# A change to a kernel

A Trainium2 kernel in raw Bass. Each change is traced through the code before it is run; then its result is given, and at the end why.

## The inputs

From the reference program:

~~~python
kernel_name = 'mk_adaln_d2_jaxref_r8_93f8ba'
~~~

The reference program's inputs, by name, type and shape:

~~~text
L0_attn_x: float32 [8, 512, 128]
L0_attn_Wq: float32 [128, 128]
L0_attn_bq: float32 [128]
L0_attn_Wk: float32 [128, 8]
L0_attn_bk: float32 [8]
L0_attn_Wv: float32 [128, 8]
L0_attn_bv: float32 [8]
L0_attn_Wo: float32 [128, 128]
L0_attn_bo: float32 [128]
L0_ffn_wg: float32 [128, 8]
L0_ffn_w1: float32 [8, 128, 512]
L0_ffn_b1: float32 [8, 512]
L0_ffn_w2: float32 [8, 512, 128]
L0_ffn_b2: float32 [8, 128]
L0_c: float32 [8, 128]
L0_wmod: float32 [128, 768]
L1_attn_qkv_w: float32 [384, 128]
L1_attn_temperature: float32 [16, 1, 1]
L1_attn_proj_w: float32 [128, 128]
L1_attn_proj_b: float32 [128]
L1_ffn_wqkv: float32 [2, 128, 1536]
L1_ffn_q_scale: float32 [2, 64]
L1_ffn_k_scale: float32 [2, 64]
L1_ffn_wo: float32 [2, 512, 128]
L1_ffn_ln_g: float32 [2, 128]
L1_ffn_ln_b: float32 [2, 128]
L1_ffn_w1: float32 [2, 128, 682]
L1_ffn_b1: float32 [2, 682]
L1_ffn_w2: float32 [2, 341, 128]
L1_ffn_b2: float32 [2, 128]
L1_c: float32 [8, 128]
L1_wmod: float32 [128, 768]
~~~

## The kernel

This version passes the check below. Parts that the changes do not touch are left out, as marked.

~~~python
import math
from contextlib import ExitStack, contextmanager
import numpy as np
import concourse.bass as bass
from concourse import mybir
F32 = mybir.dt.float32
BF16 = mybir.dt.bfloat16
I32 = mybir.dt.int32
ALU = mybir.AluOpType
ACT = mybir.ActivationFunctionType
AX = mybir.AxisListType
P = 128
B, N, C = 8, 512, 128
NT = B * N
H, D = 16, 8
# ... lines 16 to 24 left out
E, F = 8, 512
CAP = NT * 5 // 4 // E
PAIRS, HD = 4, 64
# ... lines 28 to 34 left out
class Program:
    def __init__(self, nc, ctx, ins):
        self.nc, self.ctx, self.ins, self.sems = nc, ctx, ins, {}
# ... lines 38 to 40 left out
    def sb(self, name, shape, dt=F32):
        self.count += 1
        return self.held[-1].enter_context(self.nc.sbuf_tensor(f"{name}_sb{self.count}", shape, dt))
# ... lines 44 to 49 left out
    def sem(self, name):
        if name not in self.sems:
            self.sems[name] = self.ctx.enter_context(self.nc.semaphore(name))
        return self.sems[name]
    def dram(self, name, shape, dt=F32):
        return self.nc.dram_tensor(name, shape, dt, kind="Internal").ap()
def setup(g):
    nc, ins = g.nc, g.ins
    g.pair = [g.ctx.enter_context(nc.psum_tensor(f"banks{i}", [P, 2, 512], F32)) for i in range(4)]
    g.bank = [g.pair[i // 2][:, i % 2, :] for i in range(8)]
    g.ident = g.sb("ident", [P, P])
# ... lines 61 to 69 left out
    ld, prod = g.sem("setup_loaded"), g.sem("mod_products")
    v, ex = g.sem("setup_vector"), g.sem("exp_of_c")
    with nc.Block() as block:
        @block.sync
        def _(sp):
            for dst, src in ((g.ident[:, :], ins["ident"]), (g.mean_w[:, :], ins["mean_w"]),
                             (g.maskf[:, :, :], ins["masks"]),
                             (cT[:, :, :], ins["cT"]), (wmod[:, :, :], ins["wmod"])):
                sp.dma_start(dst, src).then_inc(ld, 16)
        @block.scalar
        def _(act):
            act.wait_ge(ld, 80)
            act.activation(sil[:, :, :], cT[:, :, :], ACT.Exp, scale=-1.0).then_inc(ex, 1)
        @block.tensor
        def _(pe):
            pe.wait_ge(ld, 80)
            pe.wait_ge(v, 5)
            for layer in range(2):
                for j in range(6):
                    at = 16 * j + 8 * layer
                    mm = pe.matmul(g.bank[0][:, at:at + B], wmod[:, layer, j * C:(j + 1) * C],
                                   sil[:, layer, :], start=(layer + j == 0), stop=True, skip_group_check=True)
            mm.then_inc(prod, 1)
# ... lines 93 to 118 left out
def setup_projection(g):
# ... lines 120 to 147 left out
    g.ns = {n: g.sem("n_" + n) for n in (
        "x_loaded0", "x_loaded1", "mean", "xc", "sq", "var", "veps", "rstd", "spread", "rstd_psum", "xh", "h")}
    g.ps = {n: g.sem("p_" + n) for n in (
# ... lines 151 to 155 left out
        def _(sp):
            for dst, src in ((g.wq[:, :, :, :], g.ins["wqkv"]), (g.pcol[:, 0:5], g.ins["pcol"]),
                             (g.rope[:, :, :], g.ins["rope"]), (g.bv[:, :], g.ins["bv"])):
                sp.dma_start(dst, src).then_inc(s["setup"], 16)
        @block.gpsimd
        def _(pool):
            pool.memset(g.ones_w[:, :], 1.0)
            pool.memset(g.minus_half[:, :], -0.5).then_inc(s["part3"], 2)
            pool.memset(g.vpad[:, :, :, :], 0.0).then_inc(s["v_padded"], 1)
            pool.wait_ge(s["v_padded"], 1)
            pool.memset(g.vpad[:, :, :, D:2 * D], 1.0)
        @block.vector
        def _(dve):
            dve.wait_ge(s["setup"], 64)
            dve.reciprocal(g.pcol[:, 5:6], g.pcol[:, 4:5]).then_inc(s["setup_dve"], 1)
            dve.wait_ge(s["setup_dve"], 1)
            dve.tensor_scalar(g.pcol[:, 5:6], g.pcol[:, 5:6], 1.0 / D, None, ALU.mult)
# ... lines 173 to 201 left out
        mm = pe.matmul(g.bank[1][:, c:c + 1], g.sq[:, c * P:(c + 1) * P], g.mean_w[:, 0:1],
                       start=True, stop=True, skip_group_check=True)
    mm.then_inc(s["var"], 1)
def norm_epsilon(g, dve, m):
# ... lines 206 to 208 left out
    dve.tensor_scalar(g.nvar[:, :], g.bank[1][:, 0:CH], LN_EPS, None, ALU.add).then_inc(s["veps"], 1)
# ... lines 210 to 224 left out
        mm = pe.matmul(g.bank[1][:, c * P:(c + 1) * P], g.nspread[:, c, :], g.ident[:, :],
                       start=True, stop=True, skip_group_check=True)
    mm.then_inc(s["rstd_psum"], 1)
def norm_finish(g, dve, m, slot, scale, shift, col, readers):
# ... lines 229 to 233 left out
    for sem, value in readers:
        dve.wait_ge(sem, value)
# ... lines 236 to 238 left out
def project(g, layer, x):
# ... lines 240 to 244 left out
    with nc.Block() as block:
        @block.sync
        def _(sp):
            def batch(it, slot, last):
                if not isinstance(it, int):
                    sp.wait_ge(g.ns["xc"], it + (base + 1))
                    norm_load(g, sp, it + (base + 2), slot, x[it + (2 - lo)])
                sp.wait_ge(s["v_stored"], it * 17 + 1)
                sp.dma_start(g.v_dram[it].rearrange("c p m -> p c m"),
                             g.vpad[:, :, :, :].rearrange("p c h w -> p c (h w)")).then_inc(s["v_stored"], 16)
                for w in range(2):
                    sp.wait_ge(s["part3"], it * 2 + w + 3)
                    for part in range(PARTS):
                        sp.dma_start(g.qk_dram[it, w, :, part].rearrange("u d h n -> u (d h) n"),
                                     g.parts[:, w, part, :]).then_inc(s["parts_stored"], 16)
            for slot in range(2):
                norm_load(g, sp, lo + base + slot, slot, x[slot])
            paired(sp, lo, hi, batch)
            sp.wait_ge(s["parts_stored"], hi * 2 * PARTS * 16)
            sp.wait_ge(s["v_stored"], hi * 17)
# ... lines 265 to 380 left out
        def _(dve):
            def rotate(it, w, slot):
                dve.wait_ge(s["qk_psum"], it * 4 + 2 * w + 1)
                dve.wait_ge(s["rot"], it * 2)
                dve.scalar_tensor_tensor(out=g.ra[:, w, :], in0=g.bank[2 + 2 * w][:, :],
                                         scalar=g.pcol[:, 2 * w:2 * w + 1], in1=g.rope[:, 0, :],
                                         op0=ALU.add, op1=ALU.mult).then_inc(s["ra"], 1)
                dve.wait_ge(s["qk_psum"], it * 4 + 2 * w + 2)
                dve.scalar_tensor_tensor(out=g.rb[:, w, :], in0=g.bank[3 + 2 * w][:, :],
                                         scalar=g.pcol[:, 2 * w + 1:2 * w + 2], in1=g.rope[:, 1, :],
                                         op0=ALU.add, op1=ALU.mult).then_inc(s["rb"], 1)
# ... lines 392 to 394 left out
                dve.tensor_tensor(g.qk[:, 2 * slot + w, :], g.ra[:, w, :], g.rb[:, w, :], ALU.add).then_inc(s["rot"], 1)
# ... lines 396 to 461 left out
def setup_attention(g):
# ... lines 463 to 483 left out
    g.as_ = {n: g.sem("a_" + n) for n in (
# ... lines 485 to 487 left out
    g.loaded = [g.sem(f"a_loaded{i}") for i in range(UNITS)]
    g.attention_setups += 1
    n_setup = g.attention_setups
    with nc.Block() as block:
        @block.sync
        def _(sp):
            sp.dma_start(g.wo[:, :, :], g.ins["wo"]).then_inc(g.as_["setup"], 16)
            sp.dma_start(g.bo[:, :], g.ins["bo"]).then_inc(g.as_["setup"], 16)
            sp.wait_ge(g.as_["setup"], 32 * n_setup)
        @block.gpsimd
        def _(pool):
            pool.memset(g.K[64:RM, :, :, :], 1.0).then_inc(g.as_["ones_set"], 1)
            pool.wait_ge(g.as_["ones_set"], n_setup)
            pool.memset(g.zero[:, :], 0.0).then_inc(g.as_["zero_set"], 1)
            pool.wait_ge(g.as_["zero_set"], n_setup)
def attend(g, layer, x, x_out):
# ... lines 504 to 522 left out
    with nc.Block() as block:
        @block.sync
        def _(sp):
            def load(i, u, wait_pv=None):
# ... lines 527 to 560 left out
            def batch(i, first, last):
                for q in range(UNITS):
# ... lines 563 to 568 left out
                    if not (first and q == 0):
                        keep(i, q - 1)
                    u = m_unit(q, first, last)
                    if u is not None:
                        move_max(i, u)
                    if q == 0 and not first:
                        pack(i)
                    if q == 3:
                        if not first:
                            store(i)
                        sp.dma_start(g.xres[:, :], x[i - lo]).then_inc(s["x_loaded"], 16)
            for u in range(3):
                load(lo, u)
# ... lines 582 to 589 left out
        def _(pe):
# ... lines 591 to 616 left out
            def b_tile(i, q, k, h):
# ... lines 618 to 624 left out
                elif ring == 0 and (not isinstance(i, int) or i):
# ... lines 626 to 646 left out
            def batch(i, first, last):
                for q in range(UNITS):
                    u, m = a_unit(q, last), m_unit(q, first, last)
                    for k in range(CH):
                        for h in range(UH):
# ... lines 652 to 658 left out
                            elif h == 3 and not (first and q == 0):
                                pv(i, q - 1, CH - 1)
                            if (q, k, h) == (2, 0, 2) and not first:
# ... lines 662 to 671 left out
        def _(act):
            def exp(i, q, k, h):
# ... lines 674 to 676 left out
                if h == 0 and (q or not isinstance(i, int) or i):
# ... lines 678 to 689 left out
            def batch(i, first, last):
                for q in range(UNITS):
                    m = m_unit(q, first, last)
                    for k in range(CH):
                        for h in range(UH):
                            exp(i, q, k, h)
                            if (k, h) == (1, 1) and not (first and q == 0):
# ... lines 697 to 704 left out
        def _(pool):
            def split_max(i, u):
# ... lines 707 to 710 left out
                pool.tensor_tensor(g.mcols[:, :, 0, :], m, g.zero[:, 0:per].rearrange("p (k h) -> p k h", h=UH),
                                   ALU.add).then_inc(s["mpart1"], 1)
# ... lines 713 to 715 left out
                pool.tensor_tensor(g.mcols[:, :, 1, :], g.mres[:, :, :],
                                   g.zero[:, 0:per].rearrange("p (k h) -> p k h", h=UH), ALU.add).then_inc(s["mpart2"], 1)
# ... lines 718 to 720 left out
            def mask_future(i, q, k):
# ... lines 722 to 725 left out
                pool.tensor_tensor(g.seen[:, 0:1], g.zero[:, 0:1], g.zero[:, 0:1], ALU.add)
# ... lines 727 to 733 left out
            def residual(i):
# ... lines 735 to 737 left out
                pool.tensor_tensor(g.xnew[:, :], g.ytmp[:, :], g.xres[:, :], ALU.add).then_inc(s["xnew"], 1)
            def batch(i, first, last):
                for q in range(UNITS):
                    m = m_unit(q, first, last)
                    if m is not None:
                        split_max(i, m)
                    for k in range(CH):
                        if (q, k) == (1, 3) and not first:
# ... lines 746 to 748 left out
                        if (q, k) == (2, 2) and not first:
# ... lines 750 to 756 left out
        def _(dve):
# ... lines 758 to 771 left out
            def output(i):
                gate = g.mod[:, 2, bass.ds(i - 1, 1)] if not isinstance(i, int) else g.mod[:, 2, i - 1:i]
                dve.wait_ge(s["yacc"], i)
                dve.wait_ge(s["xnew"], i - 1)
                dve.tensor_scalar(g.ytmp[:, :], MB[:, :], g.bo[:, layer:layer + 1], gate, ALU.add, ALU.mult)\
                   .then_inc(s["ytmp"], 1)
            def batch(i, first, last):
                for q in range(UNITS):
                    u = a_unit(q, last)
                    for k in range(CH):
                        for h in range(UH):
                            if u is not None:
                                maxima(i, u, k, h)
                            if (q, k, h) == (2, 0, 3) and not first:
                                output(i)
                            if q == 1 and k < 2 and h % 2 == 1 and not first:
# ... lines 788 to 796 left out
def setup_experts(g):
    nc = g.nc
    g.wg = g.sb("wg", [P, E])
    g.route_c = g.sb("route_c", [P, P + 3 * E])
    g.htok = g.sb("htok", [P, NT // P, C])
    g.logits = g.sb("logits", [P, NT // P, E])
# ... lines 803 to 805 left out
    g.gs = {n: g.sem("g_" + n) for n in (
        "setup", "x_loaded", "sq", "turned", "htok", "lpsum", "logits",
        "vec", "counts", "zeros", "zeroed", "scattered", "picked", "pturned", "pscaled", "x2", "x2_stored")}
    s = g.gs
    with nc.Block() as block:
        @block.gpsimd
        def _(pool):
            pool.memset(g.htok[:, :, :], 0.0).then_inc(s["zeros"], 1)
        @block.sync
        def _(sp):
            sp.wait_ge(s["zeros"], 1)
            rows = g.slots.rearrange("(p r) c -> p r c", p=P)
            n = NT // P
            sp.dma_start(rows[:, 0:n, :], g.htok[:, :, :]).then_inc(s["zeroed"], 16)
            sp.dma_start(rows[:, n:, :], g.htok[:, 0:E * CAP // P - n, :]).then_inc(s["zeroed"], 16)
            sp.wait_ge(s["zeroed"], 32)
def gate(g, x):
    nc, s = g.nc, g.gs
    base = B
    with nc.Block() as block:
        @block.sync
        def _(sp):
            def batch(it, slot, last):
                if not isinstance(it, int):
                    sp.wait_ge(g.ns["xc"], it + (base + 1))
                    norm_load(g, sp, it + (base + 2), slot, x[it + 2])
            sp.dma_start(g.wg[:, :], g.ins["wg"]).then_inc(s["setup"], 16)
            sp.dma_start(g.route_c[:, :], g.ins["route_c"]).then_inc(s["setup"], 16)
            for slot in range(2):
                norm_load(g, sp, base + slot, slot, x[slot])
            paired(sp, 0, B, batch)
        @block.tensor
        def _(pe):
            def batch(it, slot, last):
# ... lines 840 to 846 left out
                for c in range(CH):
                    mm = pe.transpose(g.bank[2][:, c * P:(c + 1) * P], g.h[:, c * P:(c + 1) * P], g.ident[:, :])
                mm.then_inc(s["turned"], 1)
                pe.wait_ge(s["logits"], it)
                for c in range(CH):
                    mm = pe.matmul(g.bank[3][:, c * E:(c + 1) * E], g.h[:, c * P:(c + 1) * P], g.wg[:, :],
# ... lines 853 to 859 left out
        def _(act):
            def batch(it, slot, last):
                if not last:
                    norm_square(g, act, it + (base + 1), slot ^ 1)
            norm_square(g, act, base, 0)
            paired(act, 0, B, batch)
        @block.gpsimd
        def _(pool):
            def batch(it, slot, last):
                norm_power(g, pool, it + base)
            paired(pool, 0, B, batch)
        @block.vector
        def _(dve):
            def chunks(tile, it):
                return tile[:, it * CH:(it + 1) * CH, :] if isinstance(it, int) else tile[:, bass.ds(it * CH, CH), :]
            def batch(it, slot, last):
                norm_repeat(g, dve, it + base)
                if not last:
                    norm_center(g, dve, it + (base + 1), slot ^ 1)
                norm_finish(g, dve, it + base, slot, 4, 3, it, [(s["lpsum"], it)])
                if not last:
                    norm_epsilon(g, dve, it + (base + 1))
                dve.wait_ge(s["turned"], it + 1)
                dve.tensor_scalar(chunks(g.htok, it), g.bank[2][:, :].rearrange("p (c n) -> p c n", c=CH),
                                  1.0, None, ALU.mult).then_inc(s["htok"], 1)
                dve.wait_ge(s["lpsum"], it + 1)
                dve.tensor_scalar(chunks(g.logits, it), g.bank[3][:, 0:CH * E].rearrange("p (c n) -> p c n", c=CH),
                                  1.0, None, ALU.mult).then_inc(s["logits"], 1)
            norm_center(g, dve, base, 0)
            norm_epsilon(g, dve, base)
            paired(dve, 0, B, batch)
def route(g):
    nc, s = g.nc, g.gs
    T = NT // P
    big = g.xc[:, 0:T * E].rearrange("p (t e) -> p t e", e=E)
    ex = g.sq[:, 0:T * E].rearrange("p (t e) -> p t e", e=E)
    hot = g.std[:, 0:T * E].rearrange("p (t e) -> p t e", e=E)
    cum = g.xh[:, 0:T * E].rearrange("p (t e) -> p t e", e=E)
    r = g.rstd[:, 0:10 * T].rearrange("p (n t) -> p n t", n=10)
    top, den, pick, pos, keep, slot = (r[:, n, :] for n in range(6))
    tri, rev = g.route_c[:, 0:P], g.route_c[:, P:P + E]
    base, ones = g.route_c[:, P + E:P + 2 * E], g.ones_w[:, 0:T]
    def wide(col):
        return col.unsqueeze(2).broadcast_to([P, T, E])
    def rows(c):
        return c.unsqueeze(1).broadcast_to([P, T, E])
    with nc.Block() as block:
        @block.vector
        def _(dve):
# ... lines 909 to 926 left out
            step(dve.tensor_copy(big, g.bank[5][:, 0:T * E].rearrange("p (t e) -> p t e", e=E)))
            for e in range(E):
                scan = dve.tensor_tensor_scan(ex[:, :, e], ones, big[:, :, e], 0.0, ALU.mult, ALU.add)
                step(scan)
            step(dve.tensor_tensor(ex, ex, big, ALU.subtract))
            step(dve.tensor_tensor(cum, ex, g.bank[4][:, 0:T * E].rearrange("p (t e) -> p t e", e=E), ALU.add))
            step(dve.tensor_tensor(big, cum, hot, ALU.mult))
            step(dve.reduce_sum(pos, big, AX.X))
            step(dve.tensor_scalar(keep, pos, float(CAP), None, ALU.is_le))
# ... lines 936 to 938 left out
            step(dve.scalar_tensor_tensor(out=slot, in0=slot, scalar=-1.0, in1=pos, op0=ALU.add, op1=ALU.add))
            step(dve.tensor_tensor(slot, slot, keep, ALU.mult))
            step(dve.tensor_copy(g.slot_out[:, :], slot))
            step(dve.tensor_scalar(keep, keep, -float(E * CAP), float(E * CAP), ALU.mult, ALU.add))
            step(dve.tensor_tensor(slot, slot, keep, ALU.add))
            step(dve.tensor_copy(g.slot_in[:, :], slot))
            g.route_steps = n
        @block.scalar
        def _(act):
            act.wait_ge(s["vec"], 2)
            act.activation(ex, big, ACT.Exp).then_inc(s["sq"], 1)
        @block.tensor
        def _(pe):
            pe.wait_ge(s["vec"], 10)
            flat = g.std[:, 0:T * E]
            pe.matmul(g.bank[4][:, 0:T * E], tri, flat, start=True, stop=True)
            pe.matmul(g.bank[5][:, 0:T * E], g.ones_w[:, :], flat, start=True, stop=True).then_inc(s["counts"], 1)
    with nc.Block() as block:
        @block.gpsimd
        def _(pool):
            for t in range(T):
                pool.indirect_dma_start(g.slots, bass.IndirectOffsetOnAxis(ap=g.slot_in[:, t:t + 1], axis=0),
# ... lines 961 to 1058 stand in the diff
    with nc.Block() as block:
        @block.gpsimd
        def _(pool):
            for it in range(B):
                if it >= 2:
                    pool.wait_ge(s["picked"], it - 1)
                for t in range(it * CH, (it + 1) * CH):
                    pool.indirect_dma_start(g.htok[:, t, :], None, g.answers,
                                            bass.IndirectOffsetOnAxis(ap=g.slot_out[:, t:t + 1], axis=0))\
                        .then_inc(gathered[it % 2], 16)
        @block.sync
        def _(sp):
            def batch(it, slot, last):
                sp.wait_ge(s["x2"], it)
                sp.dma_start(g.x_in[:, :], x1[it]).then_inc(s["x_loaded"], 16)
                sp.wait_ge(s["x2"], it + 1)
                sp.dma_start(x2[it], g.xh[:, :]).then_inc(s["x2_stored"], 16)
            paired(sp, 0, B, batch)
            sp.wait_ge(s["x2_stored"], B * 16)
        @block.vector
        def _(dve):
            def batch(it, slot, last):
                at, col = slice(it * CH, (it + 1) * CH), slice(it, it + 1)
                if not isinstance(it, int):
                    at, col = bass.ds(it * CH, CH), bass.ds(it, 1)
                dve.wait_ge(gathered[slot], it * (8 * CH) + 8 * CH * (2 - slot))
                dve.wait_ge(s["pturned"], it)
                dve.tensor_tensor(g.xc[:, :].rearrange("p (c n) -> p c n", c=CH), g.htok[:, at, :],
                                  g.gate_w[:, at].unsqueeze(2).broadcast_to([P, CH, C]), ALU.mult)\
# ... lines 1088 to 1090 left out
                dve.tensor_scalar(g.sq[:, :], g.bank[2][:, :], g.mod[:, 5, col], None, ALU.mult)\
# ... lines 1092 to 1095 left out
                dve.tensor_tensor(g.xh[:, :], g.sq[:, :], g.x_in[:, :], ALU.add).then_inc(s["x2"], 1)
            paired(dve, 0, B, batch)
        @block.tensor
        def _(pe):
            with pe.Fori(0, B) as it:
                pe.wait_ge(s["picked"], it + 1)
                pe.wait_ge(s["pscaled"], it)
                for c in range(CH):
                    mm = pe.transpose(g.bank[2][:, c * P:(c + 1) * P], g.xc[:, c * P:(c + 1) * P], g.ident[:, :])
                mm.then_inc(s["pturned"], 1)
def setup_local(g):
    nc = g.nc
    g.lw = g.sb("lw", [P, 2, 3 * INNER])
    g.lwo = g.sb("lwo", [P, 2, PAIRS, C])
    g.lw1 = g.sb("lw1", [P, 2, 2 * HID])
    g.lw2 = g.sb("lw2", [P, 2, HC, C])
# ... lines 1112 to 1114 left out
    g.turn = g.sb("l_turn", [P, 2, 2, 2, CH, HD])
# ... lines 1116 to 1118 left out
    g.xs = g.sb("l_xs", [P, N])
# ... lines 1120 to 1155 left out
    g.ls = {n: g.sem("l_" + n) for n in (
        "setup", "xr_loaded", "xf_loaded", "proj", "sq", "ss", "clip", "inv", "t1", "t2", "tsum", "kn",
        "qk_turned", "qk", "v_psum", "v", "scores", "max", "nbias", "exp", "rsum", "pnorm",
        "turned", "pt", "pv", "o", "wo", "x1", "s2", "mean", "xc", "sq2", "var", "veps", "rstd", "spread", "rstd_psum",
        "xh", "h", "gate_psum", "gate", "gelu", "value_psum", "hidden", "y2", "x2", "final", "stored")}
    g.v_shifted = [g.sem(f"l_v_shifted{c}") for c in range(CH)]
    g.xs_loaded = [g.sem(f"l_xs_loaded{c}") for c in range(CH)]
    s = g.ls
    with nc.Block() as block:
        @block.sync
        def _(sp):
            for dst, src in ((g.lw[:, :, :], g.ins["lw"]), (g.lwo[:, :, :, :], g.ins["lwo"]),
                             (g.lw1[:, :, :], g.ins["lw1"]), (g.lw2[:, :, :, :], g.ins["lw2"]),
                             (g.lcol[:, :, :], g.ins["lcol"]), (g.xpos[:, :, :, :], g.ins["xpos"]),
                             (g.lqk[:, :, :, :], g.ins["lqk"]), (g.bandf[:, :, :], g.ins["band"])):
                sp.dma_start(dst, src).then_inc(s["setup"], 16)
            sp.wait_ge(s["setup"], 8 * 16)
        @block.vector
        def _(dve):
            dve.memset(g.minus_half[:, :, :], -0.5)
            dve.memset(g.graw[:, :, :], 0.0)
            dve.wait_ge(s["setup"], 8 * 16)
            dve.tensor_copy(g.band[:, :, :, :], g.bandf[:, :, :].unsqueeze(2).broadcast_to([P, 2, PAIRS, P]))
            for layer in range(2):
                for w in range(2):
                    dve.tensor_tensor(
                        g.turn[:, layer, w, :, :, :], g.xpos[:, 2 * w:2 * w + 2, :, :],
                        g.lqk[:, layer, 2 * w:2 * w + 2, :].unsqueeze(2).broadcast_to([P, 2, CH, HD]), ALU.mult)
        @block.gpsimd
        def _(pool):
            pool.memset(g.kr[:, :, 0:W], 0.0)
            pool.memset(g.vs[:, 0, :], 0.0)
            pool.memset(g.xs[:, :], 0.0)
            pool.memset(g.s2[:, :], 0.0)
def local_input(g, x, h_out):
    nc, stored = g.nc, g.sem("h_stored")
    base = 3 * B
    with nc.Block() as block:
        @block.sync
        def _(sp):
            def batch(it, slot, last):
                if not isinstance(it, int):
                    sp.wait_ge(g.ns["xc"], it + (base + 1))
                    norm_load(g, sp, it + (base + 2), slot, x[it + 2])
                sp.wait_ge(g.ns["h"], it + (base + 1))
                sp.dma_start(h_out[it], g.h[:, :]).then_inc(stored, 16)
            for slot in range(2):
                norm_load(g, sp, base + slot, slot, x[slot])
            paired(sp, 0, B, batch)
            sp.wait_ge(stored, B * 16)
        @block.tensor
        def _(pe):
            def batch(it, slot, last):
                if not last:
                    norm_mean(g, pe, it + (base + 1), slot ^ 1)
                norm_spread(g, pe, it + base)
                if not last:
                    norm_variance(g, pe, it + (base + 1))
            norm_mean(g, pe, base, 0)
            norm_variance(g, pe, base)
            paired(pe, 0, B, batch)
        @block.scalar
        def _(act):
            def batch(it, slot, last):
                if not last:
                    norm_square(g, act, it + (base + 1), slot ^ 1)
            norm_square(g, act, base, 0)
            paired(act, 0, B, batch)
        @block.gpsimd
        def _(pool):
            def batch(it, slot, last):
                norm_power(g, pool, it + base)
            paired(pool, 0, B, batch)
        @block.vector
        def _(dve):
            def batch(it, slot, last):
                norm_repeat(g, dve, it + base)
                if not last:
                    norm_center(g, dve, it + (base + 1), slot ^ 1)
                norm_finish(g, dve, it + base, slot, 4, 3, it + B, [(stored, it * 16)])
                if not last:
                    norm_epsilon(g, dve, it + (base + 1))
            norm_center(g, dve, base, 0)
            norm_epsilon(g, dve, base)
            paired(dve, 0, B, batch)
def local_layers(g, x_in, x_mid, x_out, x3):
# ... lines 1242 to 1245 left out
    col = lambda layer, n: g.lcol[:, layer, n:n + 1]
    def after(it, per, n):
        return it * per + n if not isinstance(it, int) else max(it * per + n, 0)
    def passes(engine, batch, drain):
        batch(0, 0, 0, 0, 0, False)
        batch(1, 0, 0, 0, 1, False)
        with engine.Fori(2, B - 1) as it:
# ... lines 1253 to 1256 left out
        with engine.Fori(B + 2, 2 * B - 1) as it:
# ... lines 1258 to 1260 left out
    def layer_of(it, new):
        return (0 if it < B else 1) if isinstance(it, int) else new
    def layer_at(it, a, new):
        return layer_of(it, new) if a < CH else new
    with nc.Block() as block:
        @block.sync
        def _(sp):
            def source(b, layer):
                return x_in[b] if layer == 0 else x_mid[b - B]
            def load_xs(b, c, layer):
                if layer == 1:
                    sp.wait_ge(s["stored"], (b - (B - 1)) * 16)
                x, at = source(b, layer), c * P
                lower = 1 if c == 0 else at
                sp.dma_start(g.xs[0:C // 2, at:at + P], x[0:C // 2, at:at + P]).then_inc(g.xs_loaded[c], 16)
                sp.dma_start(g.xs[C // 2:C, lower:at + P], x[C // 2:C, lower - 1:at + P - 1])\
# ... lines 1277 to 1281 left out
            def store(it, layer):
                if layer == 1:
                    sp.wait_ge(s["final"], it - B)
                    sp.dma_start(x_out[it - (1 + B)], g.xo[:, :]).then_inc(s["stored"], 16)
                else:
                    sp.wait_ge(s["x2"], it)
                    sp.dma_start(x_mid[it - 1], g.xo[:, :]).then_inc(s["stored"], 16)
# ... lines 1289 to 1314 left out
            sp.wait_ge(s["stored"], hi * 16)
        @block.tensor
        def _(pe):
            def project(it, a, layer):
# ... lines 1319 to 1322 left out
                if a > 2 or not isinstance(it, int) or it:
                    pe.wait_ge(s["v"], it * CH + a - 2)
                for w in range(2):
                    mm = pe.matmul(QK[:, w, :], g.xs[:, c * P:(c + 1) * P], g.lw[:, layer, w * INNER:(w + 1) * INNER],
                                   start=True, stop=True)
                mm.then_inc(s["proj"], 1)
            def values(it, a, layer, projected):
# ... lines 1330 to 1332 left out
                pe.matmul(VB[:, :], g.xs[:, c * P:(c + 1) * P], g.lw[:, layer, 2 * INNER:3 * INNER],
                          start=True, stop=True).then_inc(s["v_psum"], 1)
            def turn_item(it, a, w):
# ... lines 1336 to 1342 left out
                for p in range(PAIRS):
                    mm = pe.transpose(XB[:, p * P:(p + 1) * P],
                                      src[:, 2 * p:2 * p + 2, :].rearrange("p h d -> p (h d)"), g.ident[:, :])
# ... lines 1346 to 1361 left out
            def turn(it, t, e):
                pe.wait_ge(s["pnorm"], it * 2 * CH + 2 * t + e + 1)
                pe.wait_ge(s["pt"], it * 2 * CH + 2 * t + e)
                for p in range(PAIRS):
                    mm = pe.transpose(TB[:, p * P:(p + 1) * P], g.pn[:, t % 2, e, p, :], g.ident[:, :])
                mm.then_inc(s["turned"], 1)
# ... lines 1368 to 1398 left out
            def spread(it):
                pe.wait_ge(s["spread"], it)
                for c in range(CH):
                    mm = pe.transpose(YB[:, c * P:(c + 1) * P], g.cspread[:, c, :], g.ident[:, :])
# ... lines 1403 to 1409 left out
            def value(it, j, layer):
                w, at = min(P, HID - j * P), j * P
                pe.wait_ge(s["gate"], it * HC)
                pe.wait_ge(s["hidden"], (it - 1) * HC + j)
                pe.matmul(YB[0:w, :], g.lw1[:, layer, at:at + w], g.lh[:, :], start=True, stop=True)\
                  .then_inc(s["value_psum"], 1)
            def narrow(it, layer):
                pe.wait_ge(s["hidden"], it * HC)
                for j in range(HC):
                    w = min(P, HID - j * P)
                    mm = pe.matmul(YB[:, :], g.lw2[0:w, layer, j, :], g.hm[0:w, j, :], start=(j == 0),
                                   stop=(j == HC - 1), skip_group_check=True)
                mm.then_inc(s["y2"], 1)
            def batch(it, new, old, older, age, last):
                for t in range(CH):
                    earlier = age or t
                    ahead = not last or t < 2
                    if earlier:
                        turn(it, t - 1, 0)
# ... lines 1429 to 1439 left out
                    if earlier:
                        turn(it, t - 1, 1)
                    if not last or t < 3:
                        turn_item(it, t + 1, 0)
                    if t == 0 and age > 1:
                        narrow(it - 1, older)
# ... lines 1446 to 1462 left out
            def drain(it, old):
                turn(it, -1, 0)
                turn(it, -1, 1)
                narrow(it - 1, old)
# ... lines 1467 to 1475 left out
                narrow(it, old)
# ... lines 1477 to 1482 left out
        def _(act):
# ... lines 1484 to 1494 left out
            def exps(it, t, e):
                act.wait_ge(s["nbias"], it * CH + t + 1)
                act.wait_ge(s["pnorm"], after(it, 2 * CH, 2 * t + e - 3))
                for p in range(PAIRS):
                    head = 2 * p + e
                    last = act.activation(g.pe_[:, t % 2, e, p, :], SB[:, e, p * P:(p + 1) * P], ACT.Exp,
                                          bias=g.lnb[:, t % 2, e, p:p + 1], scale=g.linv[:, t, 0, head:head + 1],
                                          accum_out=g.lsm[:, t % 2, e, p:p + 1])
                last.then_inc(s["exp"], 1)
            def copy_pt(it, t, e):
                act.wait_ge(s["turned"], it * 2 * CH + 2 * t + e + 1)
# ... lines 1506 to 1518 left out
            def gelu(it):
                act.wait_ge(s["gate"], it * HC)
                act.wait_ge(s["hidden"], (it - 1) * HC)
# ... lines 1522 to 1555 left out
        def _(pool):
            def add_turned(it, a):
# ... lines 1558 to 1562 left out
                pool.tensor_tensor(g.lts[:, :, :, :], g.lt1[:, :, :, :], g.lt2[:, :, :, :], ALU.add)\
# ... lines 1564 to 1570 left out
            def normalise(it, t, e):
# ... lines 1572 to 1574 left out
                pool.wait_ge(s["turned"], after(it, 2 * CH, m - 3))
# ... lines 1576 to 1600 left out
        def _(dve):
            def table(a, layer, k, d, n):
                return g.turn[:, layer, :, k, a % CH, d].unsqueeze(2).broadcast_to([P, 2, NH, n])
# ... lines 1604 to 1652 left out
            def residual(it):
# ... lines 1654 to 1657 left out
                dve.tensor_tensor(g.s2[0:C // 2, :], g.xr[0:C // 2, :], YB[0:C // 2, :], ALU.add)\
                   .then_inc(s["s2"], 1)
                dve.tensor_tensor(g.s2[C // 2:C, 1:N], g.xr[C // 2:C, 0:N - 1], YB[C // 2:C, 0:N - 1], ALU.add)\
                   .then_inc(s["s2"], 1)
                dve.tensor_tensor(g.x1l[:, :], g.xr[:, :], YB[:, :], ALU.add).then_inc(s["x1"], 1)
# ... lines 1663 to 1666 left out
            def epsilon(it):
                dve.wait_ge(s["var"], it)
                dve.wait_ge(s["rstd"], it - 1)
                dve.tensor_scalar(g.cvar[:, :], YB[:, 0:CH], LN_EPS, None, ALU.add).then_inc(s["veps"], 1)
# ... lines 1671 to 1675 left out
            def finish_norm(it, layer):
# ... lines 1677 to 1681 left out
                dve.tensor_scalar(g.lh[:, :], g.cxh[:, :], col(layer, 0), col(layer, 1), ALU.mult, ALU.add)\
                   .then_inc(s["h"], 1)
            def gate(it, j, layer):
# ... lines 1685 to 1687 left out
                dve.tensor_scalar(g.graw[0:w, j, :], YB[0:w, :], g.lcol[0:w, layer, at:at + 1], None, ALU.add)\
                   .then_inc(s["gate"], 1)
            def hidden(it, j, layer):
# ... lines 1691 to 1694 left out
                dve.scalar_tensor_tensor(out=g.hm[0:w, j, :], in0=YB[0:w, :],
                                         scalar=g.lcol[0:w, layer, 3 + j:4 + j], in1=g.gl[0:w, j, :],
                                         op0=ALU.add, op1=ALU.mult).then_inc(s["hidden"], 1)
            def output(it, layer):
                x2 = g.xo if layer == 0 else g.x2l
                dve.wait_ge(s["y2"], it)
                dve.wait_ge(s["stored"], (it - 1) * 16)
                dve.scalar_tensor_tensor(out=x2[:, :], in0=YB[:, :], scalar=col(layer, 2), in1=g.x1l[:, :],
                                         op0=ALU.add, op1=ALU.add).then_inc(s["x2"], 1)
                if layer == 1:
                    at = it - 1
                    scale = g.mod[:, 5, bass.ds(at, 1)] if not isinstance(at, int) else g.mod[:, 5, at:at + 1]
                    dve.wait_ge(s["x2"], it)
                    dve.wait_ge(s["xf_loaded"], (it - B) * 16)
                    dve.scalar_tensor_tensor(out=g.xo[:, :], in0=x2[:, :], scalar=scale, in1=g.xf[:, :],
                                             op0=ALU.mult, op1=ALU.add).then_inc(s["final"], 1)
            def batch(it, new, old, older, age, last):
                for t in range(CH):
# ... lines 1713 to 1715 left out
                    if t == 0 and age > 1:
                        hidden(it - 1, 2, older)
# ... lines 1718 to 1722 left out
                    if t == 3 and age:
                        hidden(it, 0, old)
# ... lines 1725 to 1730 left out
                    if t == 3 and age:
                        hidden(it, 1, old)
# ... lines 1733 to 1749 left out
            def drain(it, old):
                hidden(it - 1, 2, old)
# ... lines 1752 to 1759 left out
                for j in range(HC):
                    hidden(it, j, old)
# ... lines 1762 to 1766 left out
            rotate(0, 1, 0)
            over_norm(0, 0)
            passes(dve, batch, drain)
def build(nc, ins, out):
    with ExitStack() as ctx:
        g = Program(nc, ctx, ins)
        g.qk_dram = g.dram("qk_dram", [2 * B, 2, UNITS, PARTS, D, UH, N], BF16)
        g.v_dram = g.dram("v_dram", [2 * B, CH, P, H * VW])
        g.o_dram = g.dram("o_dram", [2 * B * UNITS, P, N])
        x1, x2, x3, hx, hy = (g.dram(n, [B, P, N]) for n in ("x1", "x2", "x3", "hx", "hy"))
        g.slots = g.dram("slots", [E * CAP, C])
        g.answers = g.dram("answers", [E * CAP, C])
        g.slots_by_expert = g.slots.rearrange("(e s p) c -> e p s c", e=E, p=P)
        g.answers_by_expert = g.answers.rearrange("(e s p) c -> e p s c", e=E, p=P)
        setup(g)
        with g.memory():
            setup_projection(g)
            with g.memory():
                setup_attention(g)
                project(g, 0, ins["xT"])
                attend(g, 0, ins["xT"], x1)
# ... lines 1788 to 1795 stand in the diff
                setup_attention(g)
                project(g, 1, x2)
                attend(g, 1, x2, x3)
            local_input(g, x3, hx)
        with g.memory():
            setup_local(g)
            local_layers(g, hx, hy, out, x3)
def heads_to_partitions(w):
    lead = w.shape[:-1]
    return np.ascontiguousarray(
        np.moveaxis(w.reshape(*lead, UNITS, UH, D), -1, -2).reshape(*lead, C))
def constants():
    i = np.arange(P)
    later = (i[None, :] > i[:, None])
    masks = np.stack([np.where(later, NEG, 0.0), np.where(later.T, NEG, 0.0)], 1).astype(np.float32)
    pos = np.arange(N, dtype=np.float32)
    freqs = (1.0 / np.float32(10000.0) ** (np.arange(0, D, 2, dtype=np.float32) / np.float32(D))).astype(np.float32)
    ang = (pos[:, None] * freqs[None, :]).astype(np.float32)
    cos, sin = np.cos(ang).T, np.sin(ang).T
    c8, s8 = np.concatenate([cos, -cos]), np.concatenate([sin, sin])
    rope = np.stack([heads_to_partitions(np.tile(t, (H, 1)).T).T for t in (c8, s8)], 1).astype(np.float32)
    tri = (i[:, None] <= i[None, :]).astype(np.float32)
    e = np.arange(E, dtype=np.float32)
    route_c = np.concatenate([tri, np.tile(np.concatenate([E - e, e * CAP, np.ones(E)]), (P, 1))], 1)
    half = np.arange(0, HD, 2, dtype=np.float32)
    f = 1.0 / np.float32(10000.0) ** (half / np.float32(HD))
# ... lines 1822 to 1824 left out
    xs = ((half + np.float32(0.4 * HD)) / np.float32(1.4 * HD))[None, :] ** power[:, None]
    xs = np.concatenate([xs, xs], -1)
    sign = np.concatenate([-np.ones(HD // 2), np.ones(HD // 2)])
    xs_q = xs * QK_SCALE
    tables = [np.cos(ang) * xs_q, np.sin(ang) * sign * xs_q, np.cos(ang) / xs, np.sin(ang) * sign / xs]
# ... lines 1830 to 1834 left out
    return {"route_c": route_c.astype(np.float32), "xpos": np.ascontiguousarray(xpos),
            "band": band.astype(np.float32),
            "ident": np.eye(P, dtype=np.float32), "mean_w": np.full((P, P), 1.0 / C, np.float32),
            "masks": masks, "rope": np.ascontiguousarray(rope)}
def layouts(a):
    h2p = heads_to_partitions
    turn = np.r_[D // 2:D, 0:D // 2]
    def turned(w):
        return w.reshape(*w.shape[:-1], H, D)[..., turn].reshape(w.shape)
# ... lines 1844 to 1847 left out
    zero = np.zeros((C, C), np.float32)
    w1 = a["L1_attn_qkv_w"].T
    wqkv = np.stack([
        np.stack([h2p(wq), h2p(turned(wq)), h2p(wk), h2p(turned(wk)), wv, zero], 1),
        np.stack([h2p(w1[:, 0:C]), h2p(w1[:, C:2 * C]), w1[:, 2 * C:3 * C], zero, zero, zero], 1)], 1)
    temp = np.repeat(a["L1_attn_temperature"].reshape(H), D)
    pcol = np.stack([h2p(bq), h2p(turned(bq)), h2p(bk), h2p(turned(bk)), h2p(temp)], 1)
# ... lines 1855 to 1866 left out
    lw2 = np.zeros((P, 2, HC, C), np.float32)
# ... lines 1868 to 1870 left out
    return {
        "wg": a["L0_ffn_wg"], "ew1": a["L0_ffn_w1"],
        "ew2": a["L0_ffn_w2"].reshape(E, F // P, P, C).transpose(0, 2, 1, 3),
        "eb1": a["L0_ffn_b1"].reshape(E, F // P, P).transpose(0, 2, 1),
        "eb2": np.repeat(a["L0_ffn_b2"][:, None, :], P, 1),
        "lw": a["L1_ffn_wqkv"].transpose(1, 0, 2),
        "lqk": np.tile(np.stack([qs, qs[:, turn_l], ks, ks[:, turn_l]], 1), (P, 1, 1, 1)),
        "lwo": a["L1_ffn_wo"].reshape(2, PAIRS, P, C).transpose(2, 0, 1, 3),
        "lw1": a["L1_ffn_w1"].transpose(1, 0, 2), "lw2": lw2, "lcol": lcol,
        "xT": a["L0_attn_x"].transpose(0, 2, 1),
# ... lines 1881 to 1886 left out
def kernel(**inputs):
# ... lines 1888 to 1892 left out
    ins = {k[3:]: nc.dram_tensor(k, v.shape, mybir.dt.from_np(v.dtype), kind="ExternalInput").ap()
           for k, v in arrays.items()}
    out = nc.dram_tensor("out_0", (B, C, N), F32, kind="ExternalOutput").ap()
    build(nc, ins, out)
    r = run_bass_kernel_spmd(nc, [arrays], core_ids=[0])
    return np.ascontiguousarray(r.results[0]["out_0"].transpose(0, 2, 1))
~~~

## The check

Each version is built for the chip and then run in the instruction-level simulator with its race detector on. The run must end, and the outputs must be finite and agree with the reference within bounds. A version can fail by a data race, a semaphore race, a deadlock, NaN or inf, wrong values, a read of memory that it has not written, or a refusal by the build. The simulator fills memory that was never written with NaN and refuses most reads of bytes that still belong to an earlier tile. The race detector takes semaphore waits and drains, with what follows from them, as order. Queue order serves between TensorE's matmuls and transposes, except in the row-tile case below; on another engine it does not order a compute instruction's write after an earlier compute instruction's read, whatever the distance. It also counts as data races, when nothing orders them, two engines on one PSUM bank and 32-partition quadrant, reads included; two matmuls from different row tiles of one tiling mode into one bank and quadrant; and two Pool instructions in which different Q7 cores both read or both write the same 16 partitions, the cores being counted from each operand's start partition. A wait on an engine's compute instruction covers its earlier compute instructions. Most reads of SBUF or PSUM bytes last written under another tensor's name are refused, padding included.

## Change 1, to the kernel above

~~~diff
--- before.py
+++ after.py
@@ -961,98 +961,134 @@
                                         g.htok[:, t, :], None, bounds_check=E * CAP - 1, oob_is_err=False)\
                     .then_inc(s["scattered"], 16)
             pool.wait_ge(s["scattered"], 16 * T)
+        @block.sync
+        def _(sp):
+            for e in range(2):
+                load_weights(g, sp, e, e)
 def setup_expert_loop(g):
     g.ew1 = g.sb("ew1", [P, 2, F])
     g.ew2 = g.sb("ew2", [P, 2, F])
     g.eb1 = g.sb("eb1", [P, 2, F // P])
     g.eb2 = g.sb("eb2", [P, 2, C])
-    g.eh = g.sb("eh", [P, F // P, CAP])
-    g.exT = g.sb("exT", [P, CAP])
+    g.eh = g.sb("eh", [P, 2, F // P, CAP])
+    g.exT = g.sb("exT", [P, 2, CAP])
     g.es = {n: g.sem("e_" + n) for n in ("turned", "xT", "hidden", "relu", "answer", "biased", "stored")}
     g.eload = [g.sem(f"e_loaded{i}") for i in range(2)]
+    g.ewload = [g.sem(f"e_weights{i}") for i in range(2)]
+def load_weights(g, sp, e, par):
+    sp.dma_start(g.ew1[:, par, :], g.ins["ew1"][e]).then_inc(g.ewload[par], 16)
+    sp.dma_start(g.ew2[:, par, :].rearrange("p (f c) -> p f c", c=C), g.ins["ew2"][e]).then_inc(g.ewload[par], 16)
+    sp.dma_start(g.eb1[:, par, :], g.ins["eb1"][e]).then_inc(g.ewload[par], 16)
+    sp.dma_start(g.eb2[:, par, :], g.ins["eb2"][e]).then_inc(g.ewload[par], 16)
 def experts(g):
     nc, s = g.nc, g.es
-    ST = CAP // P
+    ST, FT = CAP // P, F // P
     HALF = CAP // 2
     xs = [g.qk[:, :, :], g.ra[:, :, :]]
     ys = [g.rb[:, :, :], g.res[:, :, :]]
     def tile(t):
         return t.rearrange("p a n -> p (a n)")[:, 0:CAP].rearrange("p (s c) -> p s c", c=C)
+    def pairs(engine, two):
+        two(0, True, False)
+        with engine.Fori(1, E // 2 - 1) as i:
+            two(i, False, False)
+        two(E // 2 - 1, False, True)
     with nc.Block() as block:
         @block.sync
         def _(sp):
-            def load(e, par):
-                sp.dma_start(g.ew1[:, par, :], g.ins["ew1"][e]).then_inc(g.eload[par], 16)
-                sp.dma_start(g.ew2[:, par, :].rearrange("p (f c) -> p f c", c=C), g.ins["ew2"][e])\
-                  .then_inc(g.eload[par], 16)
-                sp.dma_start(g.eb1[:, par, :], g.ins["eb1"][e]).then_inc(g.eload[par], 16)
-                sp.dma_start(g.eb2[:, par, :], g.ins["eb2"][e]).then_inc(g.eload[par], 16)
+            def load_slots(e, par):
                 sp.dma_start(tile(xs[par]), g.slots_by_expert[e]).then_inc(g.eload[par], 16)
-            def two(i, last):
+            def two(i, first, last):
                 for par in range(2):
-                    if par == 0:
-                        sp.wait_ge(s["answer"], i * 2 * ST)
-                        load(i * 2 + 1, 1)
-                    sp.wait_ge(s["biased"], (i * 2 + par + 1) * ST)
-                    sp.dma_start(g.answers_by_expert[i * 2 + par], tile(ys[par])).then_inc(s["stored"], 16)
-                    if par == 0 and not last:
-                        load(i * 2 + 2, 0)
-            load(0, 0)
-            with sp.Fori(0, E // 2 - 1) as i:
-                two(i, False)
-            two(E // 2 - 1, True)
+                    e = i * 2 + par
+                    if not (last and par):
+                        if not (first and par == 0):
+                            sp.wait_ge(s["answer"], e * ST)
+                            load_weights(g, sp, e + 1, par ^ 1)
+                            load_slots(e + 1, par ^ 1)
+                    sp.wait_ge(s["biased"], (e + 1) * ST)
+                    sp.dma_start(g.answers_by_expert[e], tile(ys[par])).then_inc(s["stored"], 16)
+            for e in range(2):
+                load_slots(e, e)
+            pairs(sp, two)
             sp.wait_ge(s["stored"], 16 * E)
         @block.tensor
         def _(pe):
-            with pe.Fori(0, E // 2) as i:
+            def turn(e, par, nth):
+                pe.wait_ge(g.eload[par], nth * 16 + 16)
+                pe.wait_ge(s["xT"], e * 2)
+                for t in range(ST):
+                    bank, col = (g.bank[0], t * P) if t < 4 else (g.bank[1], 0)
+                    mm = pe.transpose(bank[:, col:col + P], tile(xs[par])[:, t, :], g.ident[:, :])
+                mm.then_inc(s["turned"], 1)
+            def widen(e, par, nth):
+                pe.wait_ge(g.ewload[par], nth * 64 + 64)
+                pe.wait_ge(s["xT"], e * 2 + 2)
+                for f in range(FT):
+                    for half in range(2):
+                        n = f * 2 + half
+                        if not (isinstance(e, int) and e * 8 + n < 4):
+                            pe.wait_ge(s["relu"], e * 8 + n - 3)
+                        pe.matmul(g.bank[2 + n % 4][:, 0:HALF], g.ew1[:, par, f * P:(f + 1) * P],
+                                  g.exT[:, par, half * HALF:(half + 1) * HALF], start=True, stop=True)\
+                          .then_inc(s["hidden"], 1)
+            def narrow(e, par):
+                pe.wait_ge(s["relu"], e * 8 + 8)
+                for t in range(ST):
+                    if not (isinstance(e, int) and e * ST + t < 2):
+                        pe.wait_ge(s["biased"], e * ST + t - 1)
+                    bank = g.bank[6 + t % 2]
+                    for f in range(FT):
+                        mm = pe.matmul(bank[:, 0:C], g.eh[:, par, f, t * P:(t + 1) * P],
+                                       g.ew2[:, par, f * C:(f + 1) * C], start=(f == 0), stop=(f == FT - 1))
+                    mm.then_inc(s["answer"], 1)
+            def two(i, first, last):
                 for par in range(2):
-                    pe.wait_ge(g.eload[par], i * 80 + 80)
-                    pe.wait_ge(s["xT"], (i * 2 + par) * 2)
-                    for t in range(ST):
-                        bank, col = (g.bank[0], t * P) if t < 4 else (g.bank[1], 0)
-                        mm = pe.transpose(bank[:, col:col + P], tile(xs[par])[:, t, :], g.ident[:, :])
-                    mm.then_inc(s["turned"], 1)
-                    pe.wait_ge(s["xT"], (i * 2 + par) * 2 + 2)
-                    for f in range(F // P):
+                    e = i * 2 + par
+                    widen(e, par, i)
+                    if not (last and par):
+                        turn(e + 1, par ^ 1, i + par)
+                    narrow(e, par)
+            turn(0, 0, 0)
+            pairs(pe, two)
+        @block.scalar
+        def _(act):
+            def two(i, first, last):
+                for par in range(2):
+                    e = i * 2 + par
+                    if not first:
+                        act.wait_ge(s["answer"], (e - 1) * ST)
+                    for f in range(FT):
                         for half in range(2):
                             n = f * 2 + half
-                            pe.wait_ge(s["relu"], (i * 2 + par) * 8 + n - 3) if n >= 4 else None
-                            pe.matmul(g.bank[2 + n % 4][:, 0:HALF], g.ew1[:, par, f * P:(f + 1) * P],
-                                      g.exT[:, half * HALF:(half + 1) * HALF], start=True, stop=True)\
-                              .then_inc(s["hidden"], 1)
-                    pe.wait_ge(s["relu"], (i * 2 + par) * 8 + 8)
-                    for t in range(ST):
-                        if t >= 2:
-                            pe.wait_ge(s["biased"], (i * 2 + par) * ST + t - 1)
-                        for f in range(F // P):
-                            mm = pe.matmul(g.bank[6 + t % 2][:, 0:C], g.eh[:, f, t * P:(t + 1) * P],
-                                           g.ew2[:, par, f * C:(f + 1) * C], start=(f == 0), stop=(f == F // P - 1))
-                        mm.then_inc(s["answer"], 1)
-                    pe.wait_ge(s["biased"], (i * 2 + par + 1) * ST)
-        @block.scalar
-        def _(act):
-            with act.Fori(0, E // 2) as i:
-                for par in range(2):
-                    act.wait_ge(s["answer"], (i * 2 + par) * ST)
-                    for f in range(F // P):
-                        for half in range(2):
-                            n = f * 2 + half
-                            act.wait_ge(s["hidden"], (i * 2 + par) * 8 + n + 1)
-                            act.activation(g.eh[:, f, half * HALF:(half + 1) * HALF], g.bank[2 + n % 4][:, 0:HALF],
-                                           ACT.Relu, bias=g.eb1[:, par, f:f + 1]).then_inc(s["relu"], 1)
+                            act.wait_ge(s["hidden"], e * 8 + n + 1)
+                            act.activation(g.eh[:, par, f, half * HALF:(half + 1) * HALF],
+                                           g.bank[2 + n % 4][:, 0:HALF], ACT.Relu, bias=g.eb1[:, par, f:f + 1])\
+                               .then_inc(s["relu"], 1)
+            pairs(act, two)
         @block.vector
         def _(dve):
-            with dve.Fori(0, E // 2) as i:
+            def copy_turned(e, par):
+                dve.wait_ge(s["turned"], e + 1)
+                if not (isinstance(e, int) and e < 2):
+                    dve.wait_ge(s["hidden"], (e - 1) * 8)
+                dve.tensor_copy(g.exT[:, par, 0:512], g.bank[0][:, :]).then_inc(s["xT"], 1)
+                dve.tensor_copy(g.exT[:, par, 512:CAP], g.bank[1][:, 0:CAP - 512]).then_inc(s["xT"], 1)
+            def bias(e, par, t):
+                if t == 0 and not (isinstance(e, int) and e < 2):
+                    dve.wait_ge(s["stored"], (e - 1) * 16)
+                dve.wait_ge(s["answer"], e * ST + t + 1)
+                dve.tensor_tensor(tile(ys[par])[:, t, :], g.bank[6 + t % 2][:, 0:C], g.eb2[:, par, :],
+                                  ALU.add).then_inc(s["biased"], 1)
+            def two(i, first, last):
                 for par in range(2):
-                    dve.wait_ge(s["turned"], i * 2 + par + 1)
-                    dve.wait_ge(s["hidden"], (i * 2 + par) * 8)
-                    dve.tensor_copy(g.exT[:, 0:512], g.bank[0][:, :]).then_inc(s["xT"], 1)
-                    dve.tensor_copy(g.exT[:, 512:CAP], g.bank[1][:, 0:CAP - 512]).then_inc(s["xT"], 1)
-                    dve.wait_ge(s["stored"], (i * 2 + par) * 16)
+                    e = i * 2 + par
+                    if not (last and par):
+                        copy_turned(e + 1, par ^ 1)
                     for t in range(ST):
-                        dve.wait_ge(s["answer"], (i * 2 + par) * ST + t + 1)
-                        dve.tensor_tensor(tile(ys[par])[:, t, :], g.bank[6 + t % 2][:, 0:C], g.eb2[:, par, :],
-                                          ALU.add).then_inc(s["biased"], 1)
+                        bias(e, par, t)
+            copy_turned(0, 0)
+            pairs(dve, two)
 def combine(g, x1, x2):
     nc, s = g.nc, g.gs
     gathered = [g.sem(f"g_gathered{i}") for i in range(2)]
@@ -1788,8 +1824,8 @@
             with g.memory():
                 setup_experts(g)
                 gate(g, x1)
+                setup_expert_loop(g)
                 route(g)
-                setup_expert_loop(g)
                 experts(g)
                 combine(g, x1, x2)
             with g.memory():
~~~

### Trace

1. The diff, hunk by hunk.
 - `route`, second Block: SP gains `load_weights` for experts 0 and 1, touching `ew1/ew2/eb1/eb2` halves 0 and 1 and `ewload[0..1]`.
 - `setup_expert_loop`: `eh` and `exT` gain a parity dim of 2; new semaphores `e_weights0/1`.
 - `experts`, SP: weights and slots load apart; new guards and order; the first and last pairs are peeled by `pairs`.
 - PE: split into `turn`, `widen`, `narrow`, with `turn(e+1)` ahead of `narrow(e)`; the closing `pe.wait_ge(s["biased"], (i * 2 + par + 1) * ST)` goes. Banks 0-7.
 - ACT: writes `eh[:, par]`; the `answer` wait becomes `(e - 1) * ST`, skipped in the first pair.
 - DVE: `copy_turned(e+1)` ahead of `bias(e)`; the `hidden` wait becomes `(e - 1) * 8`, the `stored` wait `(e - 1) * 16`.
 - `build`: `setup_expert_loop` moves before `route`.

2. Sizes. CAP = 4096*5//4//8 = 640, ST = 5, FT = 4, HALF = 320. `eh` grows from 10,240 to 20,480 bytes per partition and `exT` from 2,560 to 5,120: 12.5 KiB in all. The total cannot be formed from the printed lines. The matmul outputs of 320 and 128 fp32 fit one 2 KiB bank, and five transposes fill bank 0 and 128 columns of bank 1.

3. Do the early weight loads have buffers and semaphores? `setup_expert_loop(g)` now precedes `route(g)`, so the names exist. Each parity receives four DMAs, 64 in total, and `widen(e, par, i)` waits `nth * 64 + 64`, which is 64 for e = 0 and 1. ACT reads `eb1` only after `hidden`, which follows PE's wait; DVE reads `eb2` only after `answer`. That closes.

4. Slot counts. `turn(0, 0, 0)` waits `eload[0]` >= 16. In two(0), `turn(1, 1, 0)` waits `eload[1]` >= 16 and `turn(2, 0, 1)` waits `eload[0]` >= 32. For e = 6, `turn(7, 1, 3)` waits 64. Each parity gets four slot loads, so 64 is the right last value.

5. Can SP reload a half still in use? At e = 1 it waits `answer` >= 5, then loads expert 2 into half 0. Expert 0's matmuls, and the relus before them, are done. `eb2` half 0 is read by DVE's bias(0, 4), which `answer` does not cover; SP has however already passed `biased` >= 5 at e = 0. At e = 6 the guards are `answer` >= 30 and `biased` >= 30, loading expert 7. The same waits ensure the earlier full count of `eload` and `ewload` was consumed before the next increments, so those semaphores are sound.

6. Progress. PE issues turn(0); DVE copies, `xT` = 2; widen(0) runs with ACT to `relu` = 8; turn(1) makes `turned` = 2; DVE copies expert 1 before bias(0), so narrow(0) gets its `biased` counts. At e = 1, turn(2) needs SP's load after `answer` >= 5 and `biased` >= 5, both reachable from expert 0. At the last, e = 7, no turn is asked for. No cycle appears.

7. `exT` and `eh` reuse. copy_turned(2) waits `hidden` >= 8, expert 0's widen finished. ACT at e = 2 waits `answer` >= 5, narrow(0) finished. Experts 0 and 1 use fresh halves. Banks 0/1 are guarded by `xT` >= 2e, and banks 2-5 by `relu` >= 8e + n - 3, four matmuls back. All close.

8. Banks 6/7. `bank = g.bank[6 + t % 2]` with ST = 5: expert e's t = 4 uses bank 6 and expert e+1's t = 0 uses bank 6 again. The wait at e = 1, t = 0 is `biased` >= 5 + 0 - 1 = 4, while bias(0, 4) raises the count to 5. Is the missing one covered? Before narrow(1), turn(2) waits `eload[0]` >= 32, a load issued by SP after `biased` >= 5. So it closes there, and likewise through e = 6. At e = 7 `if not (last and par)` skips the turn: narrow(7), t = 0 waits `biased` >= 34 while bias(6, 4) is the 35th. Its other waits (`relu` 64, `xT` 16, `ewload[1]` 256) do not carry the 35th: SP issued that load after `biased` >= 30, and copy_turned(7) precedes bias(6). So PE's write and DVE's read of bank 6 are unordered at the last expert. The Trainium skill's PSUM page treats such an overlap in one bank and quadrant as a collision.

9. The `stored` wait. `bias` runs `dve.wait_ge(s["stored"], (e - 1) * 16)` for e >= 2. At e = 2 the value is 16, meant as "store 0 landed". Who may have incremented? SP issues store 0 after `biased` >= 5 and store 1 after `biased` >= 10, with no wait on `stored` between them. DVE reaches the wait after bias(1, 4), which raised `biased` to 10, so store 1 may have been issued by then. Formerly the wait was `(i * 2 + par) * 16`, all stores so far, so no mix could satisfy it.

10. Does anything order store 0's completion before store 1's increments? Both are SP DMAs on one semaphore. The Trainium skill's DMA page says completion is not FIFO per issuing engine, and that two DMAs in flight sharing a semaphore let a partial wait pass on the later one's increments. SP's intervening waits are on `answer` and `biased`, which name no DMA. Thus `stored` >= 16 can be met by increments of store 1, and bias(2, 0) would overwrite `ys[0]` while store 0 reads it. The same repeats for e = 3 to 7.

11. Ranking. Step 9's fault stands in program order from expert 2, step 8's only at expert 7; both are unordered on every schedule by the semaphores alone. The first met is the wait on `stored` that increments of different stores can meet. The forecast is a semaphore race, with a data race on bank 6 as the next candidate.

Verdict before the run: it fails with a semaphore race (chance of passing: 4 in 100).

### Result

The version failed with a data race.

~~~text
PsumBankConflict: PSUM bank conflict (core 0): PE WRITE(banks3) and the earlier DVE READ(banks3) both use PSUM bank 6, partitions 0-31, and nothing orders them: the earlier instruction is DVE instruction #830 and engine PE is only synchronized with DVE instructions through #829.
Prior Instruction I-5871 : DVE TensorTensor wait:S[e_answer]>=35 out=[dt.float32@rb_sb30_set+512:[[1024, 128], [1, 128]]] in=[dt.float32@banks3_set:[[1024, 128], [1, 128]], dt.float32@eb2_sb68_set:[[256, 128], [1, 128]]] op=AluOpType.add  update:S[e_biased]++1
Current Instruction I-5567 :  PE Matmult wait:S[e_biased]>=34 out=[dt.float32@banks3_set:[[1024, 128], [1, 128]]] in=[dt.float32@ew2_sb66_set+512:[[1024, 128], [1, 128]], dt.float32@eh_sb69_set+2560:[[5120, 128], [1, 128]]] start_tensor_calc=True stop_tensor_calc=False tile_size=(128, 128) tile_position=(0, 0) 
~~~

## Why change 1 failed

Another version passed the same check. Against the failing version:

~~~diff
--- before.py
+++ after.py
@@ -1037,7 +1037,7 @@
                 for t in range(ST):
                     if not (isinstance(e, int) and e * ST + t < 2):
                         pe.wait_ge(s["biased"], e * ST + t - 1)
-                    bank = g.bank[6 + t % 2]
+                    bank = g.bank[6 + (par * ST + t) % 2]
                     for f in range(FT):
                         mm = pe.matmul(bank[:, 0:C], g.eh[:, par, f, t * P:(t + 1) * P],
                                        g.ew2[:, par, f * C:(f + 1) * C], start=(f == 0), stop=(f == FT - 1))
@@ -1078,7 +1078,7 @@
                 if t == 0 and not (isinstance(e, int) and e < 2):
                     dve.wait_ge(s["stored"], (e - 1) * 16)
                 dve.wait_ge(s["answer"], e * ST + t + 1)
-                dve.tensor_tensor(tile(ys[par])[:, t, :], g.bank[6 + t % 2][:, 0:C], g.eb2[:, par, :],
+                dve.tensor_tensor(tile(ys[par])[:, t, :], g.bank[6 + (par * ST + t) % 2][:, 0:C], g.eb2[:, par, :],
                                   ALU.add).then_inc(s["biased"], 1)
             def two(i, first, last):
                 for par in range(2):
~~~

The message's DVE instruction waits `e_answer` >= 35, which is `e * ST + t + 1` at e = 6, t = 4. The PE matmul waits `e_biased` >= 34, which is `e * ST + t - 1` at e = 7, t = 0. The failing code picks `g.bank[6 + t % 2]`, so both use bank 6. The DVE read itself makes `biased` 35, so a wait for 34 leaves it open.

ST = 5 is odd, so t = 4 and the next t = 0 share a bank while the wait looks two tiles back. The old kernel used the same banks, but `pe.wait_ge(s["biased"], (i * 2 + par + 1) * ST)` closed each expert. Earlier experts are covered by `turn(e + 1)`, whose slot load SP issues only after the previous expert's biases. `if not (last and par)` drops that turn at e = 7.

The repair's `6 + (par * ST + t) % 2`, in both PE and DVE, numbers tiles continuously: e = 7, t = 0 takes bank 7, last read by the 34th bias. That is a cure.

The deciding rule is in the message and the skill's PSUM page: two engines that touch one bank and quadrant at the same time collide on the chip too. Nothing excludes it there, although `widen(7)` lies between and makes it unlikely; not run.

The trace in hindsight. Step 8 named the exact pair and counts. Step 11 went wrong: it put steps 9 and 10 first because `stored` is waited on at an earlier expert, taking for granted that the checker would report that wait. The failing run reached expert 7, and the passing version keeps `dve.wait_ge(s["stored"], (e - 1) * 16)` unchanged.

So the simulator accepts that wait, for a reason that neither run shows. The skill's DMA page does say that two DMAs in flight on one semaphore can satisfy a partial count, but the overwrite that step 10 concludes does not follow, and step 11's "both are unordered" is false for it. `bias(e)` comes after `copy_turned(e)`, and so after the full count of slot load e, which SP issues after store e - 2. Both transfers have 128 partitions outermost, so by that page they use the same 16 engines, and on one engine and queue a later descriptor's completion guarantees that an earlier one has finished reading. `ys[par]` has therefore been read before it is overwritten; this was not run on a chip.

The bank conflict needed no such assumption. With ST = 5, `e * ST + t - 1` = 34 against the 35th bias, and the skipped turn, settle it from the printed code. Step 11 had this finding and ranked it second.

To carry over. When a change drops a per-iteration wait on two alternating PSUM banks, check whether the tile count per iteration is odd: a bank chosen by the inner index then repeats across the boundary while a two-back wait covers the other bank. Check the peeled last trip, where a covering wait may vanish.
